# A change to a kernel

A Trainium2 kernel in Tile for eight cores. Each change is traced through the code before it is run; then its result is given, and at the end why.

## The reference

~~~python
import numpy as np
import jax
import jax.numpy as jnp
def _softmax(x, axis=-1):
    return jax.nn.softmax(x, axis=axis)
def _gelu(x):
    return jax.nn.gelu(x, approximate=True)
def _silu(x):
    return jax.nn.silu(x)
def _sigmoid(x):
    return jax.nn.sigmoid(x)
def _layernorm(x, axis=-1, eps=1e-05):
    m = jnp.mean(x, axis=axis, keepdims=True)
    v = jnp.var(x, axis=axis, keepdims=True)
    return (x - m) / jnp.sqrt(v + eps)
def _scatter_add(tgt, idx, src, axis=0):
    return tgt.at[idx].add(src)
def _segment_sum(src, seg, n):
    return jax.ops.segment_sum(src, seg, n)
kernel_name = 'mk_macaron_d1_jaxref_r8_df00b2'
def setup_float32(seed: int=0):
    np.random.seed(seed)
    _w = jnp.asarray
    def _L0_attn_setup():
        import jax, jax.numpy as jnp
        import numpy as np
        D_MODEL = 128
        key = jax.random.key(0)
        k1, k2, k3, k4 = jax.random.split(key, 4)
        B, T, D, E = (8, 256, 128, 128)
        x = jax.random.normal(k1, (B, T, D), dtype=jnp.float32)
        Wq = jax.random.normal(k2, (D, E), dtype=jnp.float32) * (1.0 / np.sqrt(D))
        Wk = jax.random.normal(k3, (D, E), dtype=jnp.float32) * (1.0 / np.sqrt(D))
        Wv = jax.random.normal(k4, (D, E), dtype=jnp.float32) * (1.0 / np.sqrt(D))
        return {'x': x, 'Wq': Wq, 'Wk': Wk, 'Wv': Wv}
    _L0_attn_in = _L0_attn_setup()
    def _L0_ffn_setup():
        import jax, jax.numpy as jnp
        import numpy as np
        B, S, H, NH, E, F = (4, 128, 128, 16, 8, 512)
        D = H // NH
        EPS = 1e-05
        def _layernorm(x, g, b):
            mu = jnp.mean(x, axis=-1, keepdims=True)
            var = jnp.var(x, axis=-1, keepdims=True)
            return (x - mu) * jax.lax.rsqrt(var + EPS) * g + b
        key = jax.random.key(0)
        ks = jax.random.split(key, 16)
        s = 0.02
        return {'x': jax.random.normal(ks[0], (B, S, H), jnp.float32), 'ln1_g': jnp.ones((H,), jnp.float32), 'ln1_b': jnp.zeros((H,), jnp.float32), 'ln2_g': jnp.ones((H,), jnp.float32), 'ln2_b': jnp.zeros((H,), jnp.float32), 'wq': jax.random.normal(ks[1], (H, H), jnp.float32) * s, 'bq': jnp.zeros((H,), jnp.float32), 'wk': jax.random.normal(ks[2], (H, H), jnp.float32) * s, 'bk': jnp.zeros((H,), jnp.float32), 'wv': jax.random.normal(ks[3], (H, H), jnp.float32) * s, 'bv': jnp.zeros((H,), jnp.float32), 'wo': jax.random.normal(ks[4], (H, H), jnp.float32) * s, 'bo': jnp.zeros((H,), jnp.float32), 'gate_w': jax.random.normal(ks[5], (H, E), jnp.float32) * s, 'gate_b': jnp.zeros((E,), jnp.float32), 'w1': jax.random.normal(ks[6], (E, H, F), jnp.float32) * s, 'b1': jnp.zeros((E, F), jnp.float32), 'w2': jax.random.normal(ks[7], (E, F, H), jnp.float32) * s, 'b2': jnp.zeros((E, H), jnp.float32)}
    _L0_ffn_in = _L0_ffn_setup()
    _d = {'L0_attn_x': _L0_attn_in['x'], 'L0_attn_Wq': _L0_attn_in['Wq'], 'L0_attn_Wk': _L0_attn_in['Wk'], 'L0_attn_Wv': _L0_attn_in['Wv'], 'L0_ffn_ln1_g': _L0_ffn_in['ln1_g'], 'L0_ffn_ln1_b': _L0_ffn_in['ln1_b'], 'L0_ffn_ln2_g': _L0_ffn_in['ln2_g'], 'L0_ffn_ln2_b': _L0_ffn_in['ln2_b'], 'L0_ffn_wq': _L0_ffn_in['wq'], 'L0_ffn_bq': _L0_ffn_in['bq'], 'L0_ffn_wk': _L0_ffn_in['wk'], 'L0_ffn_bk': _L0_ffn_in['bk'], 'L0_ffn_wv': _L0_ffn_in['wv'], 'L0_ffn_bv': _L0_ffn_in['bv'], 'L0_ffn_wo': _L0_ffn_in['wo'], 'L0_ffn_bo': _L0_ffn_in['bo'], 'L0_ffn_gate_w': _L0_ffn_in['gate_w'], 'L0_ffn_gate_b': _L0_ffn_in['gate_b'], 'L0_ffn_w1': _L0_ffn_in['w1'], 'L0_ffn_b1': _L0_ffn_in['b1'], 'L0_ffn_w2': _L0_ffn_in['w2'], 'L0_ffn_b2': _L0_ffn_in['b2']}
    _x0 = _d['L0_attn_x']
    _d['L0_attn_x'] = jax.random.normal(jax.random.fold_in(jax.random.key(0), 1), (4, 512, 128), dtype=_x0.dtype)
    del _x0
    return _d
def reference_float32(L0_attn_x, L0_attn_Wq, L0_attn_Wk, L0_attn_Wv, L0_ffn_ln1_g, L0_ffn_ln1_b, L0_ffn_ln2_g, L0_ffn_ln2_b, L0_ffn_wq, L0_ffn_bq, L0_ffn_wk, L0_ffn_bk, L0_ffn_wv, L0_ffn_bv, L0_ffn_wo, L0_ffn_bo, L0_ffn_gate_w, L0_ffn_gate_b, L0_ffn_w1, L0_ffn_b1, L0_ffn_w2, L0_ffn_b2):
    def _L0_attn_ref(x, Wq, Wk, Wv):
        import jax, jax.numpy as jnp
        import numpy as np
        D_MODEL = 128
        T = x.shape[1]
        Q = x @ Wq
        K = x @ Wk
        V = x @ Wv
        scale = 1.0 / jnp.sqrt(jnp.asarray(D_MODEL, dtype=x.dtype))
        w = jnp.einsum('bte,bse->bts', Q, K) * scale
        causal = jnp.tril(jnp.ones((T, T), dtype=bool))
        w = jnp.where(causal, w, -jnp.inf)
        w = jax.nn.softmax(w, axis=-1)
        return w @ V
    def _L0_ffn_ref(x, ln1_g, ln1_b, ln2_g, ln2_b, wq, bq, wk, bk, wv, bv, wo, bo, gate_w, gate_b, w1, b1, w2, b2):
        import jax, jax.numpy as jnp
        import numpy as np
        B, S, H, NH, E, F = (4, 128, 128, 16, 8, 512)
        D = H // NH
        EPS = 1e-05
        def _layernorm(x, g, b):
            mu = jnp.mean(x, axis=-1, keepdims=True)
            var = jnp.var(x, axis=-1, keepdims=True)
            return (x - mu) * jax.lax.rsqrt(var + EPS) * g + b
        b, s, h = x.shape
        hn = _layernorm(x, ln1_g, ln1_b)
        q = (hn @ wq + bq).reshape(b, s, NH, D).transpose(0, 2, 1, 3)
        k = (hn @ wk + bk).reshape(b, s, NH, D).transpose(0, 2, 1, 3)
        v = (hn @ wv + bv).reshape(b, s, NH, D).transpose(0, 2, 1, 3)
        scores = jnp.einsum('bhqd,bhkd->bhqk', q, k) / jnp.sqrt(jnp.float32(D))
        attn = jax.nn.softmax(scores, axis=-1)
        o = jnp.einsum('bhqk,bhkd->bhqd', attn, v)
        o = o.transpose(0, 2, 1, 3).reshape(b, s, h)
        x = x + (o @ wo + bo)
        hn2 = _layernorm(x, ln2_g, ln2_b).reshape(-1, h)
        logits = hn2 @ gate_w + gate_b
        idx = jnp.argmax(logits, axis=-1)
        mid = jax.nn.relu(jnp.einsum('th,ehf->etf', hn2, w1) + b1[:, None, :])
        y = jnp.einsum('etf,efh->eth', mid, w2) + b2[:, None, :]
        moe = y[idx, jnp.arange(hn2.shape[0])]
        return x + moe.reshape(b, s, h)
    x = L0_attn_x
    x = x + 0.5 * _L0_ffn_ref(_layernorm(x, axis=-1), L0_ffn_ln1_g, L0_ffn_ln1_b, L0_ffn_ln2_g, L0_ffn_ln2_b, L0_ffn_wq, L0_ffn_bq, L0_ffn_wk, L0_ffn_bk, L0_ffn_wv, L0_ffn_bv, L0_ffn_wo, L0_ffn_bo, L0_ffn_gate_w, L0_ffn_gate_b, L0_ffn_w1, L0_ffn_b1, L0_ffn_w2, L0_ffn_b2)
    x = x + _L0_attn_ref(_layernorm(x, axis=-1), L0_attn_Wq, L0_attn_Wk, L0_attn_Wv)
    x = x + 0.5 * _L0_ffn_ref(_layernorm(x, axis=-1), L0_ffn_ln1_g, L0_ffn_ln1_b, L0_ffn_ln2_g, L0_ffn_ln2_b, L0_ffn_wq, L0_ffn_bq, L0_ffn_wk, L0_ffn_bk, L0_ffn_wv, L0_ffn_bv, L0_ffn_wo, L0_ffn_bo, L0_ffn_gate_w, L0_ffn_gate_b, L0_ffn_w1, L0_ffn_b1, L0_ffn_w2, L0_ffn_b2)
    return x
_drawn_inputs = setup_float32
def setup_float32(seed=0):
    import zlib
    import numpy as np
    out = dict(_drawn_inputs(seed))
    spreads = {'L0_ffn_ln1_g': (1.0, 0.6),
     'L0_ffn_ln1_b': (0.0, 0.8),
     'L0_ffn_ln2_g': (1.0, 0.2),
     'L0_ffn_ln2_b': (0.0, 0.403),
     'L0_ffn_bq': (0.0, 0.8),
     'L0_ffn_bk': (0.0, 0.8),
     'L0_ffn_bv': (0.0, 0.442),
     'L0_ffn_bo': (0.0, 0.1),
     'L0_ffn_gate_b': (0.0, 0.1),
     'L0_ffn_b1': (0.0, 0.45),
     'L0_ffn_b2': (0.0, 0.1)}
    factors = {'L0_ffn_wq': 8.0, 'L0_ffn_wk': 8.0, 'L0_ffn_wv': 7.476, 'L0_ffn_wo': 3.194}
    for name, (base, spread) in spreads.items():
        noise = np.random.default_rng([zlib.crc32(name.encode()), seed]).standard_normal(out[name].shape)
        drawn = base * np.exp(spread * noise) if base else spread * noise
        out[name] = jnp.asarray(drawn.astype(out[name].dtype))
    for name, factor in factors.items():
        out[name] = (out[name] * factor).astype(out[name].dtype)
    return out
def setup_inputs():
    return {k: jnp.asarray(v).astype(jnp.bfloat16) for k, v in setup_float32(0).items()}
def reference(**inputs):
    out = reference_float32(**{k: v.astype(jnp.float32) for k, v in inputs.items()})
    return jax.tree.map(lambda v: v.astype(jnp.bfloat16), out)
~~~

## The kernel

This version passes the check below. Lines that stand in the diff are not repeated here, as marked.

~~~python
import math
import concourse.bass as bass
from concourse import mybir
from concourse.libnrt import (
    TRN2_NUM_CORES_PER_NODE as NODE,
    PhysicalAddress,
    get_dma_mask_from_physical,
    logical_to_physical_core_id,
)
from concourse.kernels.custom_comms.operand import DstId, remote_transfer
F32 = mybir.dt.float32
F16 = mybir.dt.float16
BF = mybir.dt.bfloat16
I32 = mybir.dt.int32
U32 = mybir.dt.uint32
A = mybir.ActivationFunctionType
O = mybir.AluOpType
X = mybir.AxisListType.X
EPS = 1e-5
SH = 0.25
NEG = -30000.0
C1 = 35.0
ISQ8 = 1.0 / math.sqrt(8.0)
ISQ128 = 1.0 / math.sqrt(128.0)
NE = 8
def input_shard_spec():
    return {"L0_attn_x": (("core_a", "core_b"), None, None)}
def _arms(tc, engines):
    for arm in tc.SwitchCoreId(engines, n=2 * NODE):
        yield arm, arm.logical % 8
def _send(cc, arm, rank, sem, src, dst, n_eng):
    base = arm.logical - arm.logical % 8
    pd = logical_to_physical_core_id(base + rank, arm.node_id_4, trn_type="TRN2")
    m = get_dma_mask_from_physical(arm.pa.phys, pd)
    es = [e for e in range(16) if m >> e & 1][:n_eng]
    assert len(es) == n_eng
    pa = PhysicalAddress.from_phys(pd)
    cc.remote_dma_fused(
        [
            remote_transfer(
                dst_ids=[DstId(rid=pa.rid, pnc=pa.pnc)],
                dma_engine_mask=sum(1 << e for e in es),
                remote_sem=sem.sem,
                src=src,
                dst=dst,
            )
        ]
    )
QC = [0, 2, 3]
QN = [128, 64, 64]
class Kern:
    def __init__(self, tc, ins, out, cp, wp, ps_s, ps_m, ps_v):
        self.tc, self.nc, self.ins, self.out = tc, tc.nc, ins, out
        self.cp, self.wp, self.ps_s, self.ps_m, self.ps_v = cp, wp, ps_s, ps_m, ps_v
    def mps(self, shape, dt=F32):
        return self.ps_m.tile(shape, dt, tag="m", name="m")
# ... lines 57 to 110 stand in the diff
        self.mc1 = cp.tile([128, 1], F32, name="mc1")
        V.memset(self.mc1[:], -C1)
        self.mh2 = cp.tile([128, 4], F32, name="mh2")
        V.memset(self.mh2[:], -0.5)
        self.one1 = cp.tile([1, 128], F16, name="one1")
# ... lines 116 to 129 stand in the diff
        mk = cp.tile([128, 4, 4], F32, name="mk")
        G.memset(mk[:], ISQ8)
# ... lines 132 to 151 stand in the diff
        self.mask0 = cp.tile([128, 2, 2, 128], F16, name="mask0")
        for i in range(2):
            G.tensor_copy(self.mask0[:, i, i, :], self.mask1[:])
        for arm, r in _arms(tc, [mybir.EngineType.Pool]):
            h = r & 1
            G.memset(self.mask0[:, 0, 1, :], NEG if h else 0.0)
            G.memset(self.mask0[:, 1, 0, :], 0.0 if h else NEG)
            if h:
                G.memset(self.mask1[0:64, 64:128], NEG)
                G.memset(self.mask1[64:128, 0:64], 0.0)
# ... lines 162 to 198 stand in the diff
        st = self.wp.tile([128, 6], F32, tag="st", name="st", bufs=6)
        nc.vector.bn_stats(st[0:n], src)
        nc.vector.bn_aggr(mv, st[0:n])
    def rstd(self, out, var, n=128, double=False, act=True):
        nc = self.nc
        l = self.wp.tile([128, 1], F32, tag="ln", name="ln", bufs=8)
        if act:
            bias = self.eps[0:n, 1:2] if double else self.eps[0:n, 0:1]
            nc.scalar.activation(l[0:n], var, A.Ln, scale=1.0 + EPS if double else 1.0, bias=bias)
            nc.scalar.activation(out, l[0:n], A.Exp, scale=-0.5)
        else:
            if double:
                nc.vector.tensor_scalar(l[0:n], var, 1.0 + EPS, EPS * EPS, op0=O.mult, op1=O.add)
            else:
                nc.vector.tensor_scalar(l[0:n], var, EPS, None, op0=O.add)
            nc.gpsimd.tensor_tensor(out, l[0:n], self.mh2[0:n, 0:1], op=O.pow)
    def new_ffn(self, f, xs):
        cp = self.cp
        s = type("S", (), {})()
        s.f, s.xs = f, xs
        s.kT = [cp.tile([128, 128], F16, name=f"kT{f}{c}") for c in range(4)]
        s.Q = [cp.tile([128, 4, QN[t]], F16, name=f"Q{f}{t}") for t in range(3)]
        s.h0 = [cp.tile([QN[t], 128], F32, name=f"h0{f}{t}") for t in range(3)]
        s.r0 = [cp.tile([QN[t], 1], F32, name=f"r0{f}{t}") for t in range(3)]
        s.started = [False] * 3
        return s
    def front(self, s, c, act):
        nc, wp = self.nc, self.wp
        x = s.xs[c]
        mv = wp.tile([128, 2], F32, tag="mvf", name="mvf", bufs=4)
        r1 = wp.tile([128, 1], F32, tag="r1f", name="r1f", bufs=4)
        self.stats(mv[:], x)
        self.rstd(r1[:], mv[:, 1:2], double=True, act=act)
        xn = wp.tile([128, 128], F16, tag="xnf", name="xnf")
        nc.vector.tensor_scalar(xn[:], x, mv[:, 0:1], r1[:], op0=O.subtract, op1=O.mult)
        tp = self.mps([128, 128], F16)
        nc.tensor.transpose(tp[:], xn[:], self.ident[:])
        hnT = wp.tile([128, 128], F16, tag="hnT", name="hnT", bufs=3)
        if act:
            nc.scalar.activation(hnT[:], tp[:], A.Identity, scale=self.g1, bias=self.b1)
        else:
            nc.vector.tensor_scalar(hnT[:], tp[:], self.g1, self.b1, op0=O.mult, op1=O.add)
        qt = QC.index(c) if c in QC else None
        n = QN[qt] if qt is not None else 0
        kq = self.mps([128, 2, 128])
        if n:
            nc.tensor.matmul(kq[:, 0, 0:n], lhsT=self.w["wq"][:], rhs=hnT[:, 0:n], start=True, stop=True)
        nc.tensor.matmul(kq[:, 1, :], lhsT=self.w["wk"][:], rhs=hnT[:], start=True, stop=True)
        if n:
            nc.vector.scalar_tensor_tensor(
                s.Q[qt][:], kq[:, 0, 0:n].unsqueeze(1).to_broadcast([128, 4, n]), self.bq,
                self.mj[:].unsqueeze(2).to_broadcast([128, 4, n]), op0=O.add, op1=O.mult,
            )
        if act:
            nc.scalar.copy(s.kT[c][:], kq[:, 1, :])
        else:
# ... lines 255 to 268 stand in the diff
        S = self.ps_s.tile([128, 2, len(cs), 4 * n], F32, tag="S", name="S")
        for i, c in enumerate(cs):
            for gg in range(2):
                rows = slice(32 * (2 * gp + gg), 32 * (2 * gp + gg) + 32)
                nc.tensor.matmul(S[:, gg, i, :], lhsT=s.kT[c][rows, :], rhs=s.Q[qt][rows, :, :].rearrange("p j q -> p (j q)"), start=True, stop=True)
        P = wp.tile([128, 2, len(cs), 4 * n], BF, tag="P", name="P", bufs=6)
# ... lines 275 to 283 stand in the diff
        for i in range(0, len(cs), k):
            for gp in (0, 1):
                self.exp_step(s, qt, cs[i : i + k], gp)
                yield
# ... lines 288 to 306 stand in the diff
        mv = wp.tile([128, 2], F32, tag="mv2", name="mv2")
        self.stats(mv[0:n], xff[0:n], n)
        r2 = wp.tile([128, 1], F32, tag="r2", name="r2")
        self.rstd(r2[0:n], mv[0:n, 1:2], n=n, act=act)
        xn2 = wp.tile([128, 128], F16, tag="xn2", name="xn2")
        nc.vector.tensor_scalar(xn2[0:n], xff[0:n], mv[0:n, 0:1], r2[0:n], op0=O.subtract, op1=O.mult)
# ... lines 313 to 321 stand in the diff
            for i in range(eb):
                for c in range(4):
# ... lines 324 to 343 stand in the diff
            mr = wp.tile([128, eb, 4, n], F16, tag="mr%d" % n, name="mr", bufs=3)
            k = e0 // eb
            if (k + 1) * n_act // (8 // eb) > k * n_act // (8 // eb):
                nc.scalar.activation(mr[:], m[:], A.Relu)
            else:
# ... lines 349 to 370 stand in the diff
        x1 = self.x1
        cs = ([0, 1], [2], [3])[ph]
        for c in cs:
            mv = wp.tile([128, 2], F32, tag="mvf", name="mvf", bufs=4)
            r = wp.tile([128, 1], F32, tag="r1f", name="r1f", bufs=4)
            self.stats(mv[:], x1[c][:])
            self.rstd(r[:], mv[:, 1:2], act=act)
            xn = wp.tile([128, 128], F16, tag="xnf", name="xnf")
            nc.vector.tensor_scalar(xn[:], x1[c][:], mv[:, 0:1], r[:], op0=O.subtract, op1=O.mult)
            tp = self.mps([128, 128], F16)
            nc.tensor.transpose(tp[:], xn[:], self.ident[:])
            nc.vector.tensor_copy(self.xT[c][:], tp[:])
            yield
        nq = 128 * len(cs)
        GT = wp.tile([128, 256], F16, tag="GT", name="GT")
        for i, c in enumerate(cs):
            g = self.mps([128, 128])
            nc.tensor.matmul(g[:], lhsT=self.A2[:], rhs=self.xT[c][:], start=True, stop=True)
            nc.vector.tensor_copy(GT[:, i * 128 : i * 128 + 128], g[:])
        ks = list(range(cs[-1] + 1))
        S = self.mps([128, len(ks), nq])
        if ph == 0:
            nc.tensor.matmul(S[:].rearrange("p a b -> p (a b)"), lhsT=self.ident[:], rhs=self.mask0[:].rearrange("p a b q -> p (a b q)"), start=True, stop=False, skip_group_check=True)
            for k in ks:
                nc.tensor.matmul(S[:, k, :], lhsT=self.xT[k][:], rhs=GT[:, 0:nq], start=False, stop=True, skip_group_check=True)
        else:
            for k in ks:
                last = k == cs[0]
                if last:
                    nc.tensor.matmul(S[:, k, :], lhsT=self.ident[:], rhs=self.mask1[:], start=True, stop=False)
                nc.tensor.matmul(S[:, k, :], lhsT=self.xT[k][:], rhs=GT[:, 0:nq], start=not last, stop=True)
        for c in cs:
            v = self.mps([128, 128])
            nc.tensor.matmul(v[:], lhsT=self.xT[c][:], rhs=self.w["Wv"][:], start=True, stop=True)
            nc.vector.tensor_copy(self.vaug2[c][:, 0:128], v[:])
        P = wp.tile([128, 4, 128], BF, tag="P2", name="P2")
        P = P[:].rearrange("p a b -> p (a b)")[:, 0 : len(ks) * nq].rearrange("p (k q) -> p k q", k=len(ks))
        nc.scalar.activation(P, S[:], A.Exp)
        yield
        for i, c in enumerate(cs):
# ... lines 411 to 417 stand in the diff
    def forward(self):
        nc, tc, cp = self.nc, self.tc, self.cp
        self.x1 = [cp.tile([128, 128], F32, name=f"x1{c}") for c in range(4)]
        self.x2 = [cp.tile([128, 128], F32, name=f"x2{c}") for c in range(4)]
        self.xT = [cp.tile([128, 128], F16, name=f"xT{c}") for c in range(4)]
        res = [cp.tile([QN[t], 128], BF, name=f"res{t}") for t in range(3)]
# ... lines 424 to 430 stand in the diff
                    _send(cc, arm, r ^ 1, cc.sems[qt], x1[QC[qt]][0 : QN[qt], :], xdst[qt], 16)
            def send2(qt):
                for arm, r in _arms(tc, [mybir.EngineType.Pool]):
                    _send(cc, arm, 0, cc.sems[3 + qt], res[qt][:], allr[qt][:, r, :], NE)
            xs1 = [self.xb[0][:], self.xb[1][:], self.xb23[:, 0, :], self.xb23[:, 1, :]]
            s1 = self.new_ffn(0, xs1)
            s2 = self.new_ffn(1, [t[:] for t in self.x2])
            def run(g, k=10**9):
                for _ in range(k):
                    if next(g, "end") == "end":
                        return False
                return True
            def par(a, b, ka=1, kb=1):
                while True:
                    x = run(a, ka)
                    y = run(b, kb)
                    if not x and not y:
                        return
            def chain1(qt, act, n_act, fact):
                yield from self.tail(s1, qt, x1[QC[qt]][0 : QN[qt], :], act, n_act)
                send1(qt)
                yield
                cc.wait_inc(cc.sems[qt], 16, acquire=[xdst[qt]])
                yield from self.attn2(qt, act)
                for c in ([0, 1], [2], [3])[qt]:
                    self.front(s2, c, fact)
                    yield
            def chain2(qt, act, n_act):
                yield from self.tail(s2, qt, res[qt][:], act, n_act)
                send2(qt)
                yield
            def seq(*gs):
                for g in gs:
                    yield from g
            for c in range(4):
                self.front(s1, c, c == 0)
                if c == 0:
# ... lines 468 to 474 stand in the diff
            c1 = chain1(1, False, 0, False)
            run(c1)
            c2 = chain1(2, False, 2, True)
            par(c2, seq(self.steps(s2, 0, [0, 1]), self.steps(s2, 1, [0, 1]), self.steps(s2, 0, [2])))
            run(self.steps(s2, 0, [3]))
            run(self.steps(s2, 1, [2, 3]))
            d0, d1 = chain2(0, False, 0), chain2(1, False, 0)
            par(self.steps(s2, 2, range(4)), d0, 1, 2)
            run(d0)
            run(d1)
            run(chain2(2, True, 2))
            for arm, r in _arms(tc, [mybir.EngineType.Pool, mybir.EngineType.SP]):
                if r == 0:
                    for qt in range(3):
                        n = QN[qt]
                        lo = (0, 256, 384)[qt]
                        cc.wait_inc(cc.sems[3 + qt], 8 * NE, acquire=[allr[qt][:]])
                        for h in range(2):
                            nc.sync.dma_start(
                                out=self.out[:, lo + h * n : lo + h * n + n, :].rearrange("b p f -> p b f"),
                                in_=allr[qt][:, h::2, :],
                            )
def kernel(tc, ins, outs):
    nc = tc.nc
    PS = bass.MemoryType.PSUM
    with (
        tc.tile_pool(name="cp", bufs=1) as cp,
        tc.tile_pool(name="wp", bufs=2) as wp,
        tc.tile_pool(name="ps_s", bufs=2, space=PS) as ps_s,
        tc.tile_pool(name="ps_m", bufs=3, space=PS) as ps_m,
        tc.tile_pool(name="ps_v", bufs=1, space=PS) as ps_v,
    ):
        k = Kern(tc, ins, outs[0], cp, wp, ps_s, ps_m, ps_v)
        k.load()
        k.consts()
        k.forward()
~~~

## The check

Each version is built for the chip and then run in the instruction-level simulator with its race detector on. The run must end, and the outputs must be finite and agree with the reference within bounds. A version can fail by a data race, a semaphore race, a deadlock, NaN or inf, wrong values, a read of memory that it has not written, or a refusal by the build. The simulator fills memory that was never written with NaN and refuses most reads of bytes that still belong to an earlier tile. Tile gives a tile its slot at its first write; tiles of one tag take their slots in the order in which the code first writes them, while other ready work may be reordered; a deadlock over slots is found when the kernel is built.

## Change 1, to the kernel above

~~~diff
--- before.py
+++ after.py
@@ -57,54 +57,61 @@
     def load(self):
         nc, tc, cp, ins = self.nc, self.tc, self.cp, self.ins
         p = lambda n: ins["L0_ffn_" + n]
-        nc.scalar.preload_act_table_set("natural_log_exp_and_others")
-        self.xb = [cp.tile([128, 128], BF, name=f"xb{i}") for i in range(2)]
-        self.xb23 = cp.tile([128, 2, 128], BF, name="xb23")
-        xd = ins["L0_attn_x"]
-        for arm, r in _arms(tc, [mybir.EngineType.SP]):
-            h = r & 1
-            nc.sync.dma_start(out=self.xb[0][:], in_=xd[0, h * 128 : h * 128 + 128, :])
-            for k in range(2):
-                hh = h ^ k
-                nc.sync.dma_start(
-                    out=self.xb23[64 * k : 64 * k + 64, :, :],
-                    in_=xd[0, 256:512, :].rearrange("(t s p) f -> s p t f", t=2, s=2)[hh],
-                )
-                if k == 0:
-                    nc.sync.dma_start(out=self.xb[1][:], in_=xd[0, 128 - h * 128 : 256 - h * 128, :])
+        w = {n: cp.tile([128, 128], BF, name=n) for n in ("wk", "wq", "wv", "wo", "Wq", "Wk", "Wv")}
+        self.w = w
         self.vb = cp.tile([128, 8], BF, name="vb")
-        for i, n, eng in ((0, "ln1_g", nc.scalar), (1, "ln1_b", nc.scalar), (4, "bq", nc.gpsimd)):
-            eng.dma_start(out=self.vb[:, i : i + 1], in_=p(n)[:].rearrange("(p o) -> p o", o=1))
-        w = {}
-        for n, eng in (("wk", nc.scalar), ("wq", nc.scalar), ("wv", nc.scalar), ("wo", nc.sync)):
-            w[n] = cp.tile([128, 128], BF, name=n)
-            eng.dma_start(out=w[n][:], in_=p(n)[:, :])
-        for i, n in ((5, "bv"), (2, "ln2_g"), (3, "ln2_b")):
-            nc.sync.dma_start(out=self.vb[:, i : i + 1], in_=p(n)[:].rearrange("(p o) -> p o", o=1))
         self.gw = cp.tile([128, 8], BF, name="gw")
-        nc.sync.dma_start(out=self.gw[:], in_=p("gate_w")[:, :])
         self.row = cp.tile([1, 8 * 512 + 8 * 128 + 128 + 8], BF, name="row")
         o = 0
         self.b1r, o = self.row[:, o : o + 4096], o + 4096
         self.b2r, o = self.row[:, o : o + 1024], o + 1024
         self.bor, o = self.row[:, o : o + 128], o + 128
         self.gbr = self.row[:, o : o + 8]
+        self.w1 = [cp.tile([128, 4, 512], BF, name=f"w1{i}") for i in range(2)]
+        self.w2 = cp.tile([128, 8, 4, 128], BF, name="w2")
         one = lambda ap: ap.rearrange("(o n) -> o n", o=1)
-        nc.sync.dma_start(out=self.b1r, in_=one(p("b1")[:, :].flatten()))
-        nc.sync.dma_start(out=self.bor, in_=one(p("bo")[:]))
-        self.w1 = cp.tile([128, 8, 512], BF, name="w1")
-        nc.sync.dma_start(out=self.w1[:], in_=p("w1")[:, :, :].rearrange("e h f -> h e f"))
-        nc.sync.dma_start(out=self.gbr, in_=one(p("gate_b")[:]))
-        nc.sync.dma_start(out=self.b2r, in_=one(p("b2")[:, :].flatten()))
+        col = lambda eng, i, n: eng.dma_start(out=self.vb[:, i : i + 1], in_=p(n)[:].rearrange("(p o) -> p o", o=1))
+        self.xb = [cp.tile([128, 128], BF, name=f"xb{i}") for i in range(2)]
+        self.xb23 = cp.tile([128, 2, 128], BF, name="xb23")
+        xd = ins["L0_attn_x"]
+        S, G = nc.sync, nc.gpsimd
+        nc.scalar.dma_start(out=w["wq"][:], in_=p("wq")[:, :])
+        nc.scalar.dma_start(out=w["wk"][:], in_=p("wk")[:, :])
+        nc.scalar.dma_start(out=w["wv"][:], in_=p("wv")[:, :])
+        nc.scalar.preload_act_table_set("natural_log_exp_and_others")
+        col(G, 0, "ln1_g")
+        col(G, 1, "ln1_b")
+        col(G, 4, "bq")
+        for arm, r in _arms(tc, [mybir.EngineType.SP]):
+            h = r & 1
+            S.dma_start(out=self.xb[0][:], in_=xd[0, h * 128 : h * 128 + 128, :])
+            S.dma_start(out=self.xb[1][:], in_=xd[0, 128 - h * 128 : 256 - h * 128, :])
+            for k in range(2):
+                hh = h ^ k
+                S.dma_start(
+                    out=self.xb23[64 * k : 64 * k + 64, :, :],
+                    in_=xd[0, 256:512, :].rearrange("(t s p) f -> s p t f", t=2, s=2)[hh],
+                )
+        col(S, 2, "ln2_g")
+        col(S, 3, "ln2_b")
+        for i in range(2):
+            S.dma_start(out=self.w1[i][:], in_=p("w1")[4 * i : 4 * i + 4, :, :].rearrange("e h f -> h e f"))
+            if i == 0:
+                S.dma_start(out=self.b1r, in_=one(p("b1")[:, :].flatten()))
+        S.dma_start(out=w["wo"][:], in_=p("wo")[:, :])
+        col(S, 5, "bv")
+        S.dma_start(out=self.bor, in_=one(p("bo")[:]))
+        S.dma_start(out=self.gw[:], in_=p("gate_w")[:, :])
+        S.dma_start(out=self.gbr, in_=one(p("gate_b")[:]))
+        S.dma_start(out=self.w2[:], in_=p("w2")[:, :, :].rearrange("e (p c) h -> p e c h", c=4))
+        S.dma_start(out=self.b2r, in_=one(p("b2")[:, :].flatten()))
         for n in ("Wq", "Wk", "Wv"):
-            w[n] = cp.tile([128, 128], BF, name=n)
-            nc.sync.dma_start(out=w[n][:], in_=ins["L0_attn_" + n][:, :])
-        self.w2 = cp.tile([128, 8, 4, 128], BF, name="w2")
-        nc.sync.dma_start(out=self.w2[:], in_=p("w2")[:, :, :].rearrange("e (p c) h -> p e c h", c=4))
-        self.w = w
+            S.dma_start(out=w[n][:], in_=ins["L0_attn_" + n][:, :])
     def consts(self):
         nc, tc, cp = self.nc, self.tc, self.cp
         G, V = nc.gpsimd, nc.vector
+        self.warm = cp.tile([128, 432], F16, name="warm")
+        V.memset(self.warm[:], 0.0)
         self.eps = cp.tile([128, 2], F32, name="epst")
         V.memset(self.eps[:, 0:1], EPS)
         V.memset(self.eps[:, 1:2], EPS * EPS)
@@ -116,14 +123,12 @@
         V.memset(self.one1[:], 1.0)
         self.onesh = cp.tile([1, 128], F16, name="onesh")
         V.memset(self.onesh[:], 1.0 / (128.0 * SH))
-        self.R = cp.tile([128, 100], F32, name="R")
+        self.R = cp.tile([128, 72], F32, name="R")
         V.memset(self.R[:], 1.0)
-        self.vaug = [[cp.tile([128, 16, 9], F16, name=f"vaug{f}{c}") for c in range(4)] for f in range(2)]
+        self.vaug = [[cp.tile([128, 8, 2, 9], F16, name=f"vaug{f}{c}") for c in range(4)] for f in range(2)]
         self.vaug2 = [cp.tile([128, 129], F16, name=f"vaug2{c}") for c in range(4)]
-        for f in range(2):
-            for c in range(4):
-                if f == 0:
-                    V.memset(self.vaug[f][c][:], 1.0)
+        for c in range(4):
+            V.memset(self.vaug[0][c][:], 1.0)
         self.ident = cp.tile([128, 128], F16, name="ident")
         G.memset(self.ident[:], 1.0)
         G.affine_select(out=self.ident[:], in_=self.ident[:], compare_op=O.is_equal, fill=0.0, base=0, pattern=[[-1, 128]], channel_multiplier=1)
@@ -132,20 +137,24 @@
         G.affine_select(out=mk[:], in_=mk[:], compare_op=O.is_ge, fill=0.0, base=0, pattern=[[-8, 4], [-32, 4]], channel_multiplier=1)
         G.affine_select(out=mk[:], in_=mk[:], compare_op=O.is_ge, fill=0.0, base=7, pattern=[[8, 4], [32, 4]], channel_multiplier=-1)
         self.mj = cp.tile([128, 4], F32, name="mj")
-        V.tensor_reduce(self.mj[:], mk[:], axis=X, op=O.add)
         self.vec = cp.tile([128, 6], F32, name="vec")
         self.g1, self.b1, self.g2, self.b2, self.bq, self.bv = (self.vec[:, i : i + 1] for i in range(6))
-        V.tensor_copy(self.vec[:, 0:2], self.vb[:, 0:2])
-        V.tensor_copy(self.vec[:, 4:5], self.vb[:, 4:5])
+        G.tensor_copy(self.vec[:, 0:2], self.vb[:, 0:2])
+        G.tensor_copy(self.vec[:, 4:5], self.vb[:, 4:5])
+        V.tensor_reduce(self.mj[:], mk[:], axis=X, op=O.add)
     def consts2(self):
         nc, tc, cp = self.nc, self.tc, self.cp
         G, V = nc.gpsimd, nc.vector
-        for n in (5, 2, 3):
-            G.tensor_copy(self.vec[:, n : n + 1], self.vb[:, n : n + 1])
+        G.tensor_copy(self.vec[:, 2:4], self.vb[:, 2:4])
         self.identb = cp.tile([128, 128], BF, name="identb")
         G.tensor_copy(self.identb[:], self.ident[:])
+        self.ii = cp.tile([128, 64], F16, name="ii")
+        G.tensor_tensor(self.ii[:], self.ident[:, 0:64], self.ident[:, 64:128], op=O.add)
         self.iot = cp.tile([128, 8], F32, name="iot")
         G.iota(self.iot[:], pattern=[[1, 8]], base=0, channel_multiplier=0, allow_small_or_imprecise_dtypes=True)
+        self.iot2 = cp.tile([128, 4], F32, name="iot2")
+        for i in range(2):
+            G.tensor_copy(self.iot2[64 * i : 64 * i + 64, :], self.iot[64 * i : 64 * i + 64, i::2])
         self.mask1 = cp.tile([128, 128], F16, name="mask1")
         G.memset(self.mask1[:], 0.0)
         G.affine_select(out=self.mask1[:], in_=self.mask1[:], compare_op=O.is_ge, fill=NEG, base=0, pattern=[[1, 128]], channel_multiplier=-1)
@@ -162,37 +171,55 @@
         for c in range(4):
             G.memset(self.vaug2[c][:], 1.0)
             G.memset(self.vaug[1][c][:], 1.0)
+    def warm_up(self, k):
+        for _ in range(k):
+            self.nc.tensor.matmul(self.V[:, 0:432], lhsT=self.warm[:, 0:128], rhs=self.warm[:], start=True, stop=True, skip_group_check=True)
     def prep_attn2(self):
-        nc = self.nc
+        nc, cp = self.nc, self.cp
         t = self.mps([128, 2, 128], BF)
         nc.tensor.transpose(t[:, 0, :], self.w["Wq"][:], self.identb[:])
         nc.tensor.transpose(t[:, 1, :], self.w["Wk"][:], self.identb[:])
-        wt = self.cp.tile([128, 2, 128], BF, name="wqkT")
+        wt = cp.tile([128, 2, 128], BF, name="wqkT")
         nc.vector.tensor_copy(wt[:], t[:])
         a = self.mps([128, 128])
         nc.tensor.matmul(a[:], lhsT=wt[:, 0, :], rhs=wt[:, 1, :], start=True, stop=True)
-        self.A2 = self.cp.tile([128, 128], F16, name="A2")
+        self.A2 = cp.tile([128, 128], F16, name="A2")
         nc.vector.tensor_scalar(self.A2[:], a[:], ISQ128, None, op0=O.mult)
+    def prep_out(self):
+        nc, cp = self.nc, self.cp
+        b = self.mps([1, 128])
+        nc.tensor.matmul(b[:], lhsT=self.vb[:, 5:6], rhs=self.w["wo"][:], start=True, stop=False)
+        nc.tensor.matmul(b[:], lhsT=self.one1[:, 0:1], rhs=self.bor, start=False, stop=True)
+        self.bo2 = cp.tile([1, 128], F16, name="bo2")
+        nc.vector.tensor_copy(self.bo2[:], b[:])
+        t = self.mps([64, 2, 128])
+        self.identp = cp.tile([128, 2, 8, 8], BF, name="identp")
+        nc.gpsimd.tensor_copy(self.identp[:], self.identb[:].rearrange("p (a h d) -> p h a d", h=2, d=8))
+        for hp in range(2):
+            nc.tensor.matmul(t[:, hp, :], lhsT=self.identp[:, hp, :, :].rearrange("p a d -> p (a d)"), rhs=self.w["wo"][:], start=True, stop=True)
+        self.wop = cp.tile([64, 2, 128], BF, name="wop")
+        nc.vector.tensor_copy(self.wop[:], t[:])
     def prep_moe(self):
         nc, cp = self.nc, self.cp
         d = cp.tile([128, 1], F32, name="dcol")
         nc.vector.scalar_tensor_tensor(d[:], self.b2, 1.0 / SH, self.g2, op0=O.mult, op1=O.subtract)
+        nc.vector.tensor_scalar(d[:], d[:], 1.0 / 128.0, None, op0=O.mult)
         D = cp.tile([128, 128], F16, name="Dm")
-        nc.vector.memset(D[:], 1.0 / 128.0)
-        nc.vector.tensor_scalar(D[:], D[:], d[:], None, op0=O.mult)
+        nc.vector.tensor_scalar(D[:], self.ident[:], self.g2, d[:], op0=O.mult, op1=O.add)
         self.W1 = [cp.tile([128, 512], F16, name=f"W1s{e}") for e in range(8)]
         self.GW = cp.tile([128, 8], F16, name="GWs")
         for e in range(8):
             c = self.mps([128, 512])
-            nc.tensor.matmul(c[:], lhsT=D[:], rhs=self.w1[:, e, :], start=True, stop=False)
+            nc.tensor.matmul(c[:], lhsT=D[:], rhs=self.w1[e // 4][:, e % 4, :], start=True, stop=False)
             nc.tensor.matmul(c[:], lhsT=self.onesh[:], rhs=self.b1r[:, e * 512 : e * 512 + 512], start=False, stop=True)
-            nc.vector.scalar_tensor_tensor(self.W1[e][:], self.w1[:, e, :], self.g2, c[:], op0=O.mult, op1=O.add)
+            nc.vector.tensor_copy(self.W1[e][:], c[:])
             yield
         g = self.mps([128, 8])
         nc.tensor.matmul(g[:], lhsT=D[:], rhs=self.gw[:], start=True, stop=False)
         nc.tensor.matmul(g[:], lhsT=self.onesh[:], rhs=self.gbr, start=False, stop=True)
-        nc.vector.scalar_tensor_tensor(self.GW[:], self.gw[:], self.g2, g[:], op0=O.mult, op1=O.add)
+        nc.vector.tensor_copy(self.GW[:], g[:])
         self.prep_attn2()
+        self.prep_out()
         yield
     def stats(self, mv, src, n=128):
         nc = self.nc
@@ -255,14 +282,14 @@
             nc.vector.tensor_copy(s.kT[c][:], kq[:, 1, :])
         v = self.mps([128, 128])
         nc.tensor.matmul(v[:], lhsT=hnT[:], rhs=self.w["wv"][:], start=True, stop=True)
-        nc.vector.tensor_copy(self.vaug[s.f][c][:, :, 0:8], v[:].rearrange("p (h d) -> p h d", d=8))
+        nc.vector.tensor_copy(self.vaug[s.f][c][:, :, :, 0:8], v[:].rearrange("p (a h d) -> p a h d", h=2, d=8))
         if n:
             self.rstd(s.r0[qt][:], mv[0:n, 1:2], n=n, act=act)
             nc.gpsimd.tensor_scalar(s.h0[qt][:], x[0:n], mv[0:n, 0:1], s.r0[qt][:], op0=O.subtract, op1=O.mult)
     def exp_step(self, s, qt, cs, gp):
         nc, wp = self.nc, self.wp
         n = QN[qt]
-        pv = self.V[0:n, qt, :, :]
+        pv = self.pv[qt]
         if not s.started[qt]:
             s.started[qt] = True
             nc.vector.memset(pv, 0.0)
@@ -275,9 +302,17 @@
         nc.scalar.activation(P[:].rearrange("p g c q -> p (g c q)"), S[:].rearrange("p g c q -> p (g c q)"), A.Exp, bias=self.mc1[:])
         for gg in range(2):
             for i, c in enumerate(cs):
-                for j in range(4):
-                    hd = 8 * gp + 4 * gg + j
-                    nc.tensor.matmul(pv[:, hd, :], lhsT=P[:, gg, i, j * n : j * n + n], rhs=self.vaug[s.f][c][:, hd, :], start=False, stop=False, skip_group_check=True)
+                va = self.vaug[s.f][c][:].rearrange("p a h e -> p a (h e)")
+                for a in range(2):
+                    pr = 4 * gp + 2 * gg + a
+                    if n == 128:
+                        for hp in range(2):
+                            j = 2 * a + hp
+                            nc.tensor.matmul(pv[:, pr, 9 * hp : 9 * hp + 9], lhsT=P[:, gg, i, j * 128 : j * 128 + 128], rhs=va[:, pr, 8 * hp : 8 * hp + 9], start=False, stop=False, skip_group_check=True)
+                    else:
+                        nc.tensor.matmul(pv[:, pr, :], lhsT=P[:, gg, i, a * 128 : a * 128 + 128], rhs=va[:, pr, 0:17], start=False, stop=False, skip_group_check=True)
+        for _ in range(self.keep):
+            nc.tensor.matmul(self.V[:, 432:512], lhsT=self.ident[:], rhs=P[:, 0, 0, 0:80], start=True, stop=True, skip_group_check=True)
     def steps(self, s, qt, cs):
         k = 128 // QN[qt]
         cs = list(cs)
@@ -288,19 +323,34 @@
     def tail(self, s, qt, dst, act, n_act):
         nc, wp = self.nc, self.wp
         n = QN[qt]
-        pv = self.V[0:n, qt, :, :]
-        c0 = s.f * 48 + qt * 16
-        rec = self.R[0:n, c0 : c0 + 16]
-        nc.vector.reciprocal(rec, pv[:, :, 8])
-        on = wp.tile([128, 16, 8], F16, tag="on", name="on")
-        nc.vector.tensor_tensor(on[0:n], pv[:, :, 0:8], rec.unsqueeze(2).to_broadcast([n, 16, 8]), op=O.mult)
-        tp = self.mps([128, 128], F16)
-        nc.tensor.transpose(tp[:, 0:n], on[0:n].rearrange("p h d -> p (h d)"), self.ident[0:n, 0:n])
-        oT = wp.tile([128, 128], F16, tag="oT", name="oT")
-        nc.vector.tensor_scalar(oT[:, 0:n], tp[:, 0:n], self.bv, None, op0=O.add)
+        pv = self.pv[qt]
+        c0 = s.f * 32 + (0, 16, 24)[qt]
         pr = self.mps([128, 128])
-        nc.tensor.matmul(pr[0:n], lhsT=self.one1[:, 0:n], rhs=self.bor, start=True, stop=False)
-        nc.tensor.matmul(pr[0:n], lhsT=oT[:, 0:n], rhs=self.w["wo"][:], start=False, stop=True)
+        if n == 128:
+            rec = self.R[:, c0 : c0 + 16].rearrange("p (a h) -> p a h", h=2)
+            nc.vector.reciprocal(rec, pv[:, :, 8:10])
+            on = wp.tile([128, 8, 2, 8], F16, tag="on", name="on")
+            nc.vector.tensor_tensor(on[:], pv[:].rearrange("p a (h e) -> p a h e", h=2)[:, :, :, 0:8], rec.unsqueeze(3).to_broadcast([128, 8, 2, 8]), op=O.mult)
+            tp = self.mps([128, 128], F16)
+            nc.tensor.transpose(tp[:], on[:].rearrange("p a h d -> p (a h d)"), self.ident[:])
+            oT = wp.tile([128, 128], F16, tag="oT", name="oT")
+            nc.vector.tensor_copy(oT[:], tp[:])
+            nc.tensor.matmul(pr[:], lhsT=self.one1[:], rhs=self.bo2[:], start=True, stop=False)
+            nc.tensor.matmul(pr[:], lhsT=oT[:], rhs=self.w["wo"][:], start=False, stop=True)
+        else:
+            rec = self.R[:, c0 : c0 + 8]
+            nc.vector.reciprocal(rec, pv[:, :, 8])
+            on = wp.tile([128, 8, 8], F16, tag="on6", name="on6")
+            for hp in range(2):
+                h = slice(64 * hp, 64 * hp + 64)
+                nc.vector.tensor_tensor(on[h], pv[h, :, 9 * hp : 9 * hp + 8], rec[h].unsqueeze(2).to_broadcast([64, 8, 8]), op=O.mult)
+            tp = self.mps([64, 128], F16)
+            nc.tensor.transpose(tp[:], on[:].rearrange("p a d -> p (a d)"), self.ident[:])
+            oT = wp.tile([64, 128], F16, tag="oT6", name="oT6")
+            nc.vector.tensor_copy(oT[:], tp[:])
+            nc.tensor.matmul(pr[0:n], lhsT=self.one1[:, 0:n], rhs=self.bo2[:], start=True, stop=False)
+            for hp in range(2):
+                nc.tensor.matmul(pr[0:n], lhsT=oT[:, 64 * hp : 64 * hp + 64], rhs=self.wop[:, hp, :], start=False, stop=(hp == 1))
         xff = wp.tile([128, 128], F32, tag="xff", name="xff")
         nc.vector.tensor_tensor(xff[0:n], pr[0:n], s.h0[qt][:], op=O.add)
         yield
@@ -313,9 +363,10 @@
         tp2 = self.mps([128, 128], F16)
         nc.tensor.transpose(tp2[:, 0:n], xn2[0:n], self.ident[0:n, 0:n])
         xsT = wp.tile([128, 128], F16, tag="xsT", name="xsT")
-        nc.vector.tensor_scalar(xsT[:, 0:n], tp2[:, 0:n], SH, None, op0=O.add)
+        rp = 128 // n
+        nc.vector.tensor_scalar(xsT[:].rearrange("p (r q) -> p r q", r=rp), tp2[:, 0:n].unsqueeze(1).to_broadcast([128, rp, n]), SH, None, op0=O.add)
         yield
-        eb = 512 // (4 * n)
+        eb = rp
         mids = {}
         def mid(e0):
             m = self.mps([128, eb, 4, n])
@@ -324,20 +375,22 @@
                     nc.tensor.matmul(m[:, i, c, :], lhsT=self.W1[e0 + i][:, c::4], rhs=xsT[:, 0:n], start=True, stop=True)
             mids[e0] = m
         lg = self.mps([128, 8])
-        nc.tensor.matmul(lg[0:n], lhsT=xsT[:, 0:n], rhs=self.GW[:], start=True, stop=True)
+        nc.tensor.matmul(lg[:], lhsT=xsT[:], rhs=self.GW[:], start=True, stop=True)
+        mid(0)
         lgs = wp.tile([128, 8], F32, tag="lgs", name="lgs")
-        nc.vector.tensor_copy(lgs[0:n], lg[0:n])
+        nc.vector.tensor_copy(lgs[:], lg[:])
         mx = wp.tile([128, 8], F32, tag="mx", name="mx")
-        nc.vector.max(mx[0:n], lgs[0:n])
+        nc.vector.max(mx[:], lgs[:])
         ix = wp.tile([128, 8], U32, tag="ix", name="ix")
-        nc.vector.max_index(ix[0:n], mx[0:n], lgs[0:n])
+        nc.vector.max_index(ix[:], mx[:], lgs[:])
         ixf = wp.tile([128, 1], F32, tag="ixf", name="ixf")
-        nc.gpsimd.tensor_copy(ixf[0:n], ix[0:n, 0:1])
+        nc.gpsimd.tensor_copy(ixf[:], ix[:, 0:1])
         mh = wp.tile([128, 8], F32, tag="mh", name="mh")
-        nc.gpsimd.tensor_scalar(mh[0:n], self.iot[0:n], ixf[0:n], 0.5, op0=O.is_equal, op1=O.mult)
-        acc = wp.tile([128, 128], F32, tag="acc", name="acc", bufs=4)
-        nc.vector.scalar_tensor_tensor(acc[0:n], xff[0:n], 0.5, s.xs[QC[qt]][0:n], op0=O.mult, op1=O.add)
-        mid(0)
+        iot = self.iot if rp == 1 else self.iot2
+        nc.gpsimd.tensor_scalar(mh[:, 0 : 8 // rp], iot[:], ixf[:], 0.5, op0=O.is_equal, op1=O.mult)
+        base = wp.tile([128, 128], F32, tag="base", name="base", bufs=4)
+        nc.vector.scalar_tensor_tensor(base[0:n], xff[0:n], 0.5, s.xs[QC[qt]][0:n], op0=O.mult, op1=O.add)
+        acc = base if rp == 1 else None
         yield
         for e0 in range(0, 8, eb):
             m = mids[e0]
@@ -349,22 +402,33 @@
                 nc.vector.tensor_scalar(mr[:], m[:], 0.0, None, op0=O.max)
             if e0 + eb < 8:
                 mid(e0 + eb)
-            y = self.mps([128, eb, 128])
-            for i in range(eb):
-                e = e0 + i
-                nc.tensor.matmul(y[0:n, i, :], lhsT=self.one1[:, 0:n], rhs=self.b2r[:, e * 128 : e * 128 + 128], start=True, stop=False)
-                for c in range(4):
-                    nc.tensor.matmul(y[0:n, i, :], lhsT=mr[:, i, c, :], rhs=self.w2[:, e, c, :], start=False, stop=(c == 3))
-            for i in range(eb):
-                e = e0 + i
-                if e == 7:
-                    nxt = dst
-                else:
-                    a2 = wp.tile([128, 128], F32, tag="acc", name="acc", bufs=4)
-                    nxt = a2[0:n]
-                nc.vector.scalar_tensor_tensor(nxt, y[0:n, i, :], mh[0:n, e : e + 1], acc[0:n], op0=O.mult, op1=O.add)
-                if e < 7:
-                    acc = a2
+            y = self.mps([128, 128])
+            for c in range(-1, 4):
+                for i in range(eb):
+                    e = e0 + i
+                    yo = y[i * n : i * n + n, :]
+                    if c < 0:
+                        nc.tensor.matmul(yo, lhsT=self.one1[:, 0:n], rhs=self.b2r[:, e * 128 : e * 128 + 128], start=True, stop=False)
+                    else:
+                        nc.tensor.matmul(yo, lhsT=mr[:, i, c, :], rhs=self.w2[:, e, c, :], start=False, stop=(c == 3))
+            last = e0 + eb == 8
+            if last and rp == 1:
+                nxt = dst
+            elif last:
+                nxt = wp.tile([128, 128], F16, tag="acc6", name="acc6")[:]
+            else:
+                nxt = wp.tile([128, 128], F32, tag="acc", name="acc", bufs=4)[:]
+            mk = mh[:, e0 // eb : e0 // eb + 1]
+            if acc is None:
+                nc.vector.tensor_scalar(nxt, y[:], mk, None, op0=O.mult)
+            else:
+                nc.vector.scalar_tensor_tensor(nxt, y[:], mk, acc[:] if e0 == 0 else acc, op0=O.mult, op1=O.add)
+            acc = nxt
+            yield
+        if rp == 2:
+            cm = self.mps([64, 128])
+            nc.tensor.matmul(cm[:], lhsT=self.ii[:], rhs=acc, start=True, stop=True)
+            nc.vector.tensor_tensor(dst, cm[:], base[0:n], op=O.add)
             yield
     def attn2(self, ph, act):
         nc, wp = self.nc, self.wp
@@ -411,7 +475,7 @@
             o = self.mps([128, 129])
             for k in ks:
                 nc.tensor.matmul(o[:], lhsT=P[:, k, i * 128 : i * 128 + 128], rhs=self.vaug2[k][:], start=(k == 0), stop=(k == ks[-1]))
-            rec = self.R[:, 96 + c : 97 + c]
+            rec = self.R[:, 64 + c : 65 + c]
             nc.vector.reciprocal(rec, o[:, 128:129])
             nc.vector.scalar_tensor_tensor(self.x2[c][:], o[:, 0:128], rec, x1[c][:], op0=O.mult, op1=O.add)
             yield
@@ -424,7 +488,14 @@
         allr = [cp.tile([QN[t], 8, 128], BF, name=f"allr{t}") for t in range(3)]
         x1 = self.x1
         xdst = [x1[1][:], x1[2][64:128, :], x1[3][64:128, :]]
-        self.V = self.ps_v.tile([128, 3, 16, 9], F32, name="V")
+        self.V = self.ps_v.tile([128, 512], F32, name="V")
+        self.pv = [
+            self.V[:, 0:160].rearrange("p (a e) -> p a e", e=20),
+            self.V[:, 160:296].rearrange("p (a e) -> p a e", e=17),
+            self.V[:, 296:432].rearrange("p (a e) -> p a e", e=17),
+        ]
+        self.keep = 0
+        self.warm_up(16)
         with tc.collective(replica_groups=[list(range(8))], shared_outs=xdst + [a[:] for a in allr], sems=6) as cc:
             def send1(qt):
                 for arm, r in _arms(tc, [mybir.EngineType.Pool]):
@@ -468,7 +539,8 @@
                     first = self.steps(s1, 0, [0, 1, 2, 3])
                     run(first, 1)
             self.consts2()
-            par(first, self.prep_moe())
+            par(first, self.prep_moe(), 1, 2)
+            self.keep = 3
             c0 = chain1(0, False, 0, False)
             par(self.steps(s1, 1, range(4)), c0, 1, 2)
             par(self.steps(s1, 2, range(4)), c0, 1, 2)
~~~

### Trace

1. The diff, hunk by hunk.
 - `load`: reorders the DMAs, splits `w1` into two `[128, 4, 512]` tiles, and drops no load.
 - `consts`: adds `warm`, sets `R` to 72 columns and `vaug` to `[128, 8, 2, 9]`; the `vec` copies go to Pool.
 - `consts2`: copies vec 2:4 and adds `ii` and `iot2`.
 - New `warm_up` and `prep_out`; `prep_moe` folds g2 into `D`.
 - `front`: a view change on `vaug`.
 - `exp_step`: `pv = self.pv[qt]`, paired-head matmuls, and `self.keep` extra matmuls into `V[:, 432:512]`.
 - `tail`: two layouts, experts stacked over partitions for n=64, and a combine matmul `cm`.
 - `attn2`: R column 64+c.
 - `forward`: V becomes `[128, 512]` with three views, `keep` is 0 and later 3, and prep runs at a rate of 2.

2. Loads and names. `w["wq"]` through `w["Wv"]` are each DMA-written once. `vb` columns 0, 1, 4 come from Pool and 2, 3, 5 from SP. `gw`, `b1r`, `b2r`, `bor`, `gbr`, both `w1` halves and `w2` are all written. Column 5 of `vec` loses its writer. Is `self.bv` still read? The tail line that used it is removed and `prep_out` reads `vb[:, 5:6]` directly, which `col(S, 5, "bv")` writes. `self.b2` is vec column 3, covered by `G.tensor_copy(self.vec[:, 2:4], ...)`. Nothing unwritten is found.

3. `prep_moe`. Previously D[k,m] = d[k]/128 and g2*w1 was added afterwards. Now `D` = ident*g2 + d/128, so D.T @ w1 gives g2[m]*w1[m,f] + sum(d*w1)/128, the same sum. For e=0 `w1[0][:, 0]`, for e=4 `w1[1][:, 0]`, for e=7 `w1[1][:, 3]`. All are in range.

4. `prep_out`. `b` is bv@wo + bo in one group of two matmuls, with output [1,128]. `identp` permutes (a h d) to h a d, and `lhsT` of 64 columns selects the rows of wo for one head parity, giving [64,128] per hp in one 1 KiB tile. The second `start=True` clears bits only and nothing accumulates afterwards, so both halves stay intact. `wop` rows are (a, d), the order of `on6`.

5. PSUM space. The S tag is 2·1·512·4 = 4 KiB, two banks times two buffers = 4; `ps_m` is 3; V is 512·4 = 2048 bytes, 1 bank. The total is 8. Does moving `mid(0)` before the read of `lg` exhaust the three m slots? `lg` and `m` are two tiles; `lgs` frees `lg` with no need of another slot. In the loop `m`, the next `m` and `y` are three, and `mr` releases the first. No cycle is seen.

6. Paired layout, n=128. For hp=0, `va[:, pr, 0:9]` puts values in columns 0–7 and the sum in 8. For hp=1, `va[:, pr, 8:17]` puts the sum in column 9 and values in 10–17. `rec` reads `pv[:, :, 8:10]`, and the view e=10 takes columns 0–7 and 10–17. They match.
 For n=64, lhsT covers 128 columns, heads 2a and 2a+1, so the output rows split 0–63 and 64–127. `va[:, pr, 0:17]` has values at 0–7, ones at 8, values at 9–16. The tail reads `9*hp : 9*hp+8` and column 8. They match.

7. The stacked MoE, n=64. `xsT` repeats the 64 tokens twice, so `lg` has 128 rows. `iot2` holds 0,2,4,6 on the lower half and 1,3,5,7 on the upper. At e0=0 the mask column is 0, at e0=4 it is 2, at e0=6 it is 3. The `y` halves start at partitions 0 and 64. Does the second half's `start=True` clear the first half's bits in the interleaved groups? The PSUM page of the Trainium skill gives the zero region as the bank times the written 32-partition quadrants; rows 0–63 and 64–127 are separate quadrants, so each group keeps its bits. `ii` has a one where p mod 64 = q, so `cm` adds the halves, and `base` is added last.

8. R indices: f*32 + (0, 16, 24) with widths 16, 8, 8 reach 63, and 64+c reaches 67, below 72. The V views 0:160, 160:296 and 296:432 are 8·20, 8·17, 8·17, and 432:512 is 80 columns. All are disjoint by column.

9. Bits in V. `warm_up` writes `V[:, 0:432]` with `start=True`, setting bits on all those columns. `exp_step` then does `nc.vector.memset(pv, 0.0)` once per qt and per `s`, and every pv matmul has `start=False`. With bits set, the matmuls add onto zero. With `keep = 0`, `steps(s1, 0, ...)` therefore accumulates the four chunks correctly; `par(first, self.prep_moe(), 1, 2)` exhausts it before `self.keep = 3`.

10. After `self.keep = 3`, each `exp_step` ends with three matmuls to `self.V[:, 432:512]` with `start=True, stop=True`, `lhsT=self.ident[:]`, so 128 output partitions. Do disjoint columns protect the pv sums? The Trainium skill's PSUM page says that a `first_mm` matmul clears the bits of the whole 2 KiB bank holding its output, whichever bytes it writes, on every quadrant written. V is exactly one bank and all four quadrants are written, so bits over 0:432 become clear while the data stays. The same page says the next matmul without `first_mm` overwrites where the bit is clear.

11. Run `steps(s1, 1, range(4))`: n=64, k=2.
 - Trip 1, cs=[0,1], gp=0: the memset, then pr 0–3 receive chunk 0 and add chunk 1. The keeps clear every bit.
 - Trip 2, cs=[0,1], gp=1: pr 4–7 overwrite with chunk 0, which sets their bits, then add chunk 1. The keeps clear them again.
 - Trip 3, cs=[2,3], gp=0: the chunk 2 matmuls onto pr 0–3 find clear bits and overwrite the sum of chunks 0 and 1; chunk 3 then adds.
 - Trip 4 does the same to pr 4–7.
 The result holds keys 256–511 only. Values and denominator lose the same keys, so `rec` stays finite.

12. Could the keeps be moved out from between? They read the `P` of their own step and write the bank that pv uses on the same engine; each step writes three of them, and no printed line confines them to the end. `skip_group_check=True` waives the group check.

13. For `s2`, qt 0 runs with k=1 and chunks 0, 1, 2, 3 separated by keeps, so only the last chunk remains: a softmax over 128 of 512 keys. Any tail read of V beside the keeps is a same-bank pair of engines that Tile orders. The added operands are mixed F16 and BF, with nothing on Pool touching PSUM.

14. Weighing: no earlier refusal, race or cycle was found in the printed lines. The loss of earlier key chunks recurs on every pass after `keep = 3`, through `s1` qt 1 and 2 and all of `s2`. It is silent and finite, and it changes the attention output by far more than rounding, with routing flips also possible. The forecast is wrong values.

Verdict before the run: it gives wrong values (chance of passing: 6 in 100).

### Result

The version gave wrong values.

~~~text
AssertionError: relative error 3.706355e-01 > 2e-2
assert 0.3706355468580138 < 0.02
~~~

## Trying a fix

Steps 10 and 11 found it: the relative error 3.706355e-01 against 2e-2 fits lost key chunks. The `self.keep` matmuls must not clear bits. `start=False` supplies that; writing columns 432:512 in `warm_up` gives those additions defined zeros.

~~~diff
--- before.py
+++ after.py
@@ -111,5 +111,5 @@
         nc, tc, cp = self.nc, self.tc, self.cp
         G, V = nc.gpsimd, nc.vector
-        self.warm = cp.tile([128, 432], F16, name="warm")
+        self.warm = cp.tile([128, 512], F16, name="warm")
         V.memset(self.warm[:], 0.0)
         self.eps = cp.tile([128, 2], F32, name="epst")
@@ -174,5 +174,5 @@
     def warm_up(self, k):
         for _ in range(k):
-            self.nc.tensor.matmul(self.V[:, 0:432], lhsT=self.warm[:, 0:128], rhs=self.warm[:], start=True, stop=True, skip_group_check=True)
+            self.nc.tensor.matmul(self.V[:], lhsT=self.warm[:, 0:128], rhs=self.warm[:], start=True, stop=True, skip_group_check=True)
     def prep_attn2(self):
         nc, cp = self.nc, self.cp
@@ -313,5 +313,5 @@
                         nc.tensor.matmul(pv[:, pr, :], lhsT=P[:, gg, i, a * 128 : a * 128 + 128], rhs=va[:, pr, 0:17], start=False, stop=False, skip_group_check=True)
         for _ in range(self.keep):
-            nc.tensor.matmul(self.V[:, 432:512], lhsT=self.ident[:], rhs=P[:, 0, 0, 0:80], start=True, stop=True, skip_group_check=True)
+            nc.tensor.matmul(self.V[:, 432:512], lhsT=self.ident[:], rhs=P[:, 0, 0, 0:80], start=False, stop=True, skip_group_check=True)
     def steps(self, s, qt, cs):
         k = 128 // QN[qt]
~~~

After `warm_up` no matmul into V clears bits, so every key chunk adds onto its zeroed columns. The keep sums pile up in columns 432:512, which nothing reads. The warm matmul has 512 columns, exactly one bank, and `warm` grows by 160 bytes a partition. What remains is a second fault hidden by the first, such as a routing flip from the F16 rounding of `D`; the layouts and space counts look sound, so a pass is likely. Chance of passing: 88 in 100.

The patched version passed the check.

The pass confirms the cause: with the flag at `start=False` the sums in V survive, and all keep matmuls remain. It cures the fault and leaves the order of the matmuls as written. Whether the flag alone would pass, without the wider `warm` and `warm_up`, no run tested; the patched version was not run on a chip. The keep sums grow in columns 432 to 511, which no printed line reads. No other printed line needs the same mend.

## Why change 1 failed

The rule comes from the PSUM page of the Trainium skill: a `first_mm` matmul clears the written-bits of its whole bank on the quadrants it writes, whichever columns it names. Before the change, the memset was the same and the matmuls into `pv` had the same `start=False`, but no printed matmul with `start=True` wrote V. A chip would lose the same sums, since the page measured this rule on trn2.

The trace in hindsight. Step 10 decided it, by applying the bank-wide clear to `self.V[:, 432:512]`, and step 11 followed it to the lost chunks. Recounted, both hold: trips 1 to 4 are (cs=[0,1], gp 0 and 1) and (cs=[2,3], gp 0 and 1), on pr 0–3 and 4–7, with keys 256–511 remaining. Step 13's 128 of 512 also holds.

The patched version passes with `prep_moe`, `prep_out`, the head layouts, the stacked experts and the slot order untouched. That settles the doubts of steps 2 to 8 in the simulator, along with the F16 and BF mix of step 13. The failing message names no matmul; the cause rests on the rule and on the run of the patched version.

To carry over. When a change adds a `start=True` matmul to a PSUM bank that holds an unfinished sum, check bank and quadrants instead of columns: if the quadrants are shared, the next accumulating matmul onto that sum overwrites it. A sum that no later matmul adds to keeps its data.
